# A change to a kernel

A Trainium2 kernel in Tile. Each change is traced through the code before it is run; then its result is given, and at the end why.

## The inputs

The reference program's inputs, by name, type and shape:

~~~text
x: float32 [4, 64, 64, 96]
L0_conv_in_proj_w: float32 [384, 96]
L0_conv_conv_w: float32 [192, 1, 3, 3]
L0_conv_conv_b: float32 [192]
L0_conv_x_proj_weight: float32 [4, 38, 192]
L0_conv_dt_projs_weight: float32 [4, 192, 6]
L0_conv_dt_projs_bias: float32 [4, 192]
L0_conv_A_logs: float32 [768, 16]
L0_conv_Ds: float32 [768]
L0_conv_ln_gamma: float32 [192]
L0_conv_ln_beta: float32 [192]
L0_conv_out_proj_w: float32 [96, 192]
L1_conv_in_proj_w: float32 [384, 96]
L1_conv_conv_w: float32 [192, 1, 3, 3]
L1_conv_conv_b: float32 [192]
L1_conv_x_proj_weight: float32 [4, 38, 192]
L1_conv_dt_projs_weight: float32 [4, 192, 6]
L1_conv_dt_projs_bias: float32 [4, 192]
L1_conv_A_logs: float32 [768, 16]
L1_conv_Ds: float32 [768]
L1_conv_out_norm_g: float32 [192]
L1_conv_out_norm_b: float32 [192]
L1_conv_out_proj_w: float32 [96, 192]
L2_attn_Wqkv: float32 [96, 288]
L2_attn_bqkv: float32 [288]
L2_attn_Wff: float32 [96, 96]
L2_attn_bff: float32 [96]
L2_ffn_W1: float32 [384, 96]
L2_ffn_b1: float32 [384]
L2_ffn_W2: float32 [96, 384]
L2_ffn_b2: float32 [96]
L3_attn_Wqkv: float32 [96, 288]
L3_attn_bqkv: float32 [288]
L3_attn_Wff: float32 [96, 96]
L3_attn_bff: float32 [96]
L3_ffn_W1: float32 [384, 96]
L3_ffn_b1: float32 [384]
L3_ffn_W2: float32 [96, 384]
L3_ffn_b2: float32 [96]
~~~

## The kernel

This version passes the check below. Lines that stand in the diff are not repeated here, as marked.

~~~python
from contextlib import ExitStack
import numpy as np
import concourse.bass as bass
import concourse.tile as tile
from concourse import mybir
from concourse._compat import with_exitstack
F32 = mybir.dt.float32
F16 = mybir.dt.float16
# ... lines 9 to 18 stand in the diff
E = 192
# ... lines 20 to 32 stand in the diff
LN_EXP = "natural_log_exp_and_others"
SQRT_HALF = 0.7071067811865476
def scan_view(t, k, c):
    part, half = t.ap[0], t.ap[1]
    if k == 0:
        off, steps = TC * c, (HW, 1)
    elif k == 1:
        off, steps = ROWS * c, (1, HW)
    elif k == 2:
        off, steps = L - 1 - TC * c, (-HW, -1)
# ... lines 43 to 48 stand in the diff
    return t.rearrange("p h (r w) -> p h r w", w=HW)
class Consts:
    def __init__(self, nc, pool, a):
        def load(name, shape):
# ... lines 53 to 316 stand in the diff
    wp = ctx.enter_context(tc.tile_pool(name="tw", bufs=1))
    raw_p = ctx.enter_context(tc.tile_pool(name="traw", bufs=2))
    big = ctx.enter_context(tc.tile_pool(name="tbig", bufs=2))
    cp = ctx.enter_context(tc.tile_pool(name="tchunk", bufs=3))
    p_a = ctx.enter_context(tc.tile_pool(name="tp_a", bufs=3, space=PSUM))
    p_h = ctx.enter_context(tc.tile_pool(name="tp_h", bufs=3, space=PSUM))
    p_kv = ctx.enter_context(tc.tile_pool(name="tp_kv", bufs=2, space=PSUM))
    def quantised(name, shape, back=False):
        raw = raw_p.tile(shape, F32, name="raw" + ("b" if back else ""))
        nc.sync.dma_start(raw, a[name])
        q = wp.tile(shape, FP8, name=name + "q")
        nc.vector.tensor_copy(q, raw, saturate=False)
        if not back:
            return q
        f = wp.tile(shape, F32, name=name + "f")
        nc.vector.tensor_copy(f, q)
        return f
    def load(name, shape, at=0):
        t = wp.tile([at + shape[0]] + shape[1:], F32, name=name)
        nc.sync.dma_start(t[at : at + shape[0]], a[name])
        return t
    ws = {}
    for pre in layers:
        ws[pre] = {
            "kv": load(pre + "attn_kv", [C + 1, 2 * C]),
            "q_t": load(pre + "attn_q_t", [C, C + 1]),
            "ff": load(pre + "attn_Wff", [C, C]),
            "bff": load(pre + "attn_bff", [1, C], at=C),
            "w1": quantised(pre + "ffn_W1", [C, HID]),
            "b1": quantised(pre + "ffn_b1", [128, NF], back=True),
            "w2": quantised(pre + "ffn_W2", [128, NF, C]),
            "b2": quantised(pre + "ffn_b2", [C, 1], back=True),
        }
    def layernorm(t, cut, out, **quant):
        mu = p_a.tile([128, TC], F32, name="pa")
        nc.tensor.matmul(mu[:C], cst.mean_c, t[:, cut], start=True, stop=True)
        tcn = cp.tile([C, TC], F32, name="tcn")
        nc.vector.tensor_tensor(tcn, mu[:C], t[:, cut], ALU.subtract)
        sq = cp.tile([C, TC], F32, name="sq")
        nc.scalar.activation(sq, tcn, AF.Square)
        var = p_a.tile([128, TC], F32, name="pa")
        nc.tensor.matmul(var[:C], cst.mean_c, sq, start=True, stop=True)
        ln = cp.tile([C, TC], F32, name="ln")
        r = cp.tile([C, TC], F32, name="r")
        neg_rsqrt(nc, cst, var[:C], ln, r, sq)
        nc.vector.tensor_tensor(out, tcn, r, ALU.mult, **quant)
    def attention(t, w):
        tn = big.tile([C + 1, L], F32, name="tn")
        nc.gpsimd.memset(tn[C : C + 1, :], 1.0)
        vk_ps = p_kv.tile([C, C], F32, name="vk_ps")
        for c in range(NC):
            layernorm(t, slice(c * TC, (c + 1) * TC), tn[:C, c * TC : (c + 1) * TC])
            for g in range(TC // 256):
                kv_ps = p_h.tile([128, TC], F32, name="ph")
                kv_ps = kv_ps[:, : 4 * C].rearrange("p (s m) -> p s m", s=2)
                first = c * TC + g * 256
                for s in range(2):
                    nc.tensor.matmul(
                        kv_ps[:, s],
                        tn[:, first + s * 128 : first + (s + 1) * 128],
                        w["kv"],
                        start=True,
                        stop=True,
                    )
                kv = cp.tile([128, 2, 2 * C], F32, name="kv")
                nc.scalar.copy(kv, kv_ps)
                for s in range(2):
                    nc.tensor.matmul(
                        vk_ps,
                        kv[:, s, C:],
                        kv[:, s, :C],
                        start=first + s == 0,
                        stop=first + 256 == L and s == 1,
                    )
        vk = cp.tile([C, C], F32, name="vk")
        nc.vector.tensor_tensor(vk, vk_ps, cst.mask, ALU.mult)
        m_ps = p_kv.tile([C, C], F32, name="vk_ps")
        nc.tensor.matmul(m_ps, vk, w["ff"], start=True, stop=True)
        m1 = cp.tile([C, C], F32, name="m1")
        nc.vector.tensor_copy(m1, m_ps)
        m_ps = p_kv.tile([C + 1, C], F32, name="vk_ps")
        nc.tensor.matmul(m_ps, w["q_t"], m1, start=True, stop=True)
        m2 = cp.tile([C + 1, C], F32, name="m2")
        nc.vector.tensor_copy(m2, m_ps)
        nc.vector.tensor_tensor(m2[C : C + 1], m2[C : C + 1], w["bff"][C : C + 1], ALU.add)
        for c in range(NC):
            cut = slice(c * TC, (c + 1) * TC)
            o = p_a.tile([128, TC], F32, name="pa")
            nc.tensor.matmul(o[:C], m2, tn[:, cut], start=True, stop=True)
            nc.vector.tensor_tensor(t[:, cut], t[:, cut], o[:C], ALU.add)
    def ffn(t, w):
        for c in range(NC):
            cut = slice(c * TC, (c + 1) * TC)
            xq = cp.tile([C, TC], FP8, name="xq")
            layernorm(t, cut, xq, saturate=False)
            h16 = cp.tile([128, NF, TC], F16, name="h16")
            for f in range(NF):
                h_ps = p_h.tile([128, TC], F32, name="ph")
                nc.tensor.matmul(
                    h_ps, w["w1"][:, f * 128 : (f + 1) * 128], xq, start=True, stop=True
                )
                nc.scalar.copy(h16[:, f], h_ps)
                nc.vector.tensor_scalar(
                    h16[:, f], h16[:, f], w["b1"][:, f : f + 1], 0.0, ALU.add, ALU.max
                )
            hq = cp.tile([128, NF, TC], FP8, name="hq")
            nc.vector.tensor_copy(hq, h16, saturate=False)
            o = p_a.tile([128, TC], F32, name="pa")
            for f in range(NF):
                nc.tensor.matmul(o[:C], w["w2"][:, f], hq[:, f], start=f == 0, stop=f == NF - 1)
            o16 = cp.tile([C, TC], F16, name="o16")
            nc.scalar.copy(o16, o[:C])
            nc.vector.tensor_scalar_add(o16, o16, w["b2"])
            nc.vector.tensor_tensor(t[:, cut], t[:, cut], o16, ALU.add)
# ... lines 431 to 437 stand in the diff
        nc.sync.dma_start(x_out[b], t)
def body(tc, a, out):
    nc = tc.nc
# ... lines 441 to 480 stand in the diff
        a[p + "kv"] = wb[:, C:]
        a[p + "q_t"] = wb[:, :C].T
        a[p + "Wff"] = i[p + "Wff"]
        a[p + "bff"] = i[p + "bff"][None]
        p = n + "ffn_"
        a[p + "W1"] = i[p + "W1"].T
        a[p + "b1"] = i[p + "b1"].reshape(NF, 128).T
        a[p + "W2"] = i[p + "W2"].T.reshape(NF, 128, C).transpose(1, 0, 2)
        a[p + "b2"] = i[p + "b2"][:, None]
    return {k: np.ascontiguousarray(v) for k, v in a.items()}
def kernel(**inputs):
    import concourse.bacc as bacc
    from concourse.bass_utils import run_bass_kernel_spmd as run
    inputs = {k: np.asarray(v) for k, v in inputs.items()}
    arrays = {f"in_{k}": v for k, v in {**laid_out(inputs), **constants()}.items()}
    nc = bacc.Bacc("TRN2", target_bir_lowering=False, num_devices=1)
    a = {
        k[3:]: nc.dram_tensor(k, v.shape, mybir.dt.from_np(v.dtype), kind="ExternalInput").ap()
        for k, v in arrays.items()
    }
    out = nc.dram_tensor("out", (B, C, L), F32, kind="ExternalOutput").ap()
    with tile.TileContext(nc) as tc:
# ... lines 503 to 506 stand in the diff
~~~

## The check

Each version is built for the chip and then run in the instruction-level simulator with its race detector on. The run must end, and the outputs must be finite and agree with the reference within bounds. A version can fail by a data race, a semaphore race, a deadlock, NaN or inf, wrong values, a read of memory that it has not written, or a refusal by the build. The simulator fills memory that was never written with NaN and refuses most reads of bytes that still belong to an earlier tile. Tile gives a tile its slot at its first write; tiles of one tag take their slots in the order in which the code first writes them, while other ready work may be reordered; a deadlock over slots is found when the kernel is built.

## Change 1, to the kernel above

~~~diff
--- before.py
+++ after.py
@@ -9,10 +9,10 @@
 FP8 = mybir.dt.float8e5
 AF = mybir.ActivationFunctionType
 ALU = mybir.AluOpType
-AX = mybir.AxisListType
 PSUM = bass.MemoryType.PSUM
 DRAM = bass.MemoryType.DRAM
 B = 4
+NP = B // 2
 HW = 64
 L = HW * HW
 C = 96
@@ -20,13 +20,14 @@
 NS = 16
 R = 6
 K = 4
+G = 2 * K
 PAD = HW + 2
 TC = 512
 NC = L // TC
 ROWS = TC // HW
-EG = 8
-NJ = C // EG
-JG = 4
+EB = 24
+NEB = E // EB
+XD = 2 * NS + R + 1
 HID = 384
 NF = HID // 128
 EPS = 1e-5
@@ -43,6 +44,8 @@
     else:
         off, steps = L - 1 - ROWS * c, (-1, -HW)
     return bass.AP(t.tensor, t.offset + off, [part, half, [steps[0], ROWS], [steps[1], HW]])
+def view(t, off, *dims):
+    return bass.AP(t.tensor, t.offset + off, [t.ap[0]] + [list(d) for d in dims])
 def rows(t):
     if len(t.shape) == 2:
         return t.rearrange("p (r w) -> p r w", w=HW)
@@ -53,264 +56,470 @@
             t = pool.tile(shape, F32, name=name)
             nc.sync.dma_start(t, a[name])
             return t
-        self.rep = load("rep", [C, NJ, 128])
-        self.sel = load("sel", [128, C + NJ - 1])
+        self.rep = load("rep", [128, 128])
+        self.perm = load("perm", [128, K, 128])
+        self.gmask = load("gmask", [128, G])
         self.group = load("group", [C, C])
         self.mask = load("mask", [C, C])
-        self.mean_e = pool.tile([C, C], F32, name="mean_e")
-        nc.vector.memset(self.mean_e, 1.0 / E)
+        self.one_row = load("one_row", [XD, 1])
         self.mean_c = pool.tile([C, C], F32, name="mean_c")
         nc.vector.memset(self.mean_c, 1.0 / C)
         self.eps = pool.tile([128, 1], F32, name="eps")
         nc.vector.memset(self.eps, EPS)
-        self.one = pool.tile([128, 1], F32, name="one")
-        nc.vector.memset(self.one, 1.0)
 def neg_rsqrt(nc, cst, var, ln, r, sq):
-    nc.scalar.activation(ln, var, AF.Ln, bias=cst.eps[:C])
+    nc.scalar.activation(ln, var, AF.Ln, bias=cst.eps[: var.shape[0]])
     nc.scalar.activation(r, ln, AF.Exp, scale=-0.5)
     nc.scalar.activation(sq, r, AF.Square, scale=SQRT_HALF)
     nc.vector.scalar_tensor_tensor(sq, var, EPS, sq, ALU.add, ALU.mult)
     nc.vector.scalar_tensor_tensor(r, sq, 1.5, r, ALU.subtract, ALU.mult)
-@with_exitstack
-def ssm_layer(ctx: ExitStack, tc, cst, a, pre, x_in, x_out):
-    nc = tc.nc
-    wp = ctx.enter_context(tc.tile_pool(name=pre + "w", bufs=1))
-    big = ctx.enter_context(tc.tile_pool(name=pre + "big", bufs=1))
-    cp = ctx.enter_context(tc.tile_pool(name=pre + "chunk", bufs=1))
-    sp = ctx.enter_context(tc.tile_pool(name=pre + "scan", bufs=4))
-    small = ctx.enter_context(tc.tile_pool(name=pre + "small", bufs=2))
-    dp = ctx.enter_context(tc.tile_pool(name=pre + "dram", bufs=3, space=DRAM))
-    p_da = ctx.enter_context(tc.tile_pool(name=pre + "p_da", bufs=3, space=PSUM))
-    p_y = ctx.enter_context(tc.tile_pool(name=pre + "p_y", bufs=2, space=PSUM))
-    p_two = ctx.enter_context(tc.tile_pool(name=pre + "p_two", bufs=1, space=PSUM))
-    p_one = ctx.enter_context(tc.tile_pool(name=pre + "p_one", bufs=1, space=PSUM))
-    in_w = wp.tile([C, 2 * E], F32, name="in_w")
-    nc.sync.dma_start(in_w, a[pre + "in_proj_w"])
-    taps = wp.tile([C, 9, E], F32, name="taps")
-    nc.sync.dma_start(taps, a[pre + "conv_w"].unsqueeze(0).broadcast_to([C, 9, E]))
-    conv_b = wp.tile([C, 2], F32, name="conv_b")
-    nc.sync.dma_start(conv_b, a[pre + "conv_b"])
-    dt_b = wp.tile([C, K, 2], F32, name="dt_b")
-    nc.sync.dma_start(dt_b, a[pre + "dt_projs_bias"])
-    ds_k = wp.tile([C, 2, K], F32, name="ds_k")
-    nc.sync.dma_start(ds_k, a[pre + "Ds"])
-    gam = wp.tile([C, 2], F32, name="gam")
-    nc.sync.dma_start(gam, a[pre + "gamma"])
-    bet = wp.tile([C, 2], F32, name="bet")
-    nc.sync.dma_start(bet, a[pre + "beta"])
-    out_w = wp.tile([C, 2, C], F32, name="out_w")
-    nc.sync.dma_start(out_w, a[pre + "out_proj_w"])
-    a_col = wp.tile([128, K, 2, NJ], F32, name="a_col")
-    nc.sync.dma_start(a_col, a[pre + "A_logs"])
-    xp_t = wp.tile([C, K, 2, R + 2 * NS], F32, name="xp_t")
-    nc.sync.dma_start(xp_t, a[pre + "x_proj_t"])
-    xp_dt = wp.tile([R, K, E], F32, name="xp_dt")
-    nc.sync.dma_start(xp_dt, a[pre + "x_proj_dt"])
-    dt_w = wp.tile([R, K, E], F32, name="dt_w")
-    nc.sync.dma_start(dt_w, a[pre + "dt_projs_weight"])
-    nc.vector.tensor_tensor(
-        taps, taps, in_w[:, :E].unsqueeze(1).broadcast_to([C, 9, E]), ALU.mult
-    )
-    nc.scalar.activation(a_col, a_col, AF.Exp)
-    nc.vector.tensor_scalar_mul(a_col, a_col, -1.0)
-    ds = wp.tile([C, 2], F32, name="ds")
-    nc.vector.tensor_reduce(ds, ds_k, AX.X, ALU.add)
-    bc_w = wp.tile([C, K, 2, 2, 128], F32, name="bc_w")
-    dl_w = wp.tile([C, K, 2, E], F32, name="dl_w")
-    for k in range(K):
+class Phase:
+    def __init__(self, pre, pair, x_in, x_out):
+        self.pre, self.pair, self.x_in, self.x_out = pre, pair, x_in, x_out
+class Scans:
+    def __init__(self, tc, ctx, cst, a):
+        nc = self.nc = tc.nc
+        self.tc, self.cst, self.a = tc, cst, a
+        def pool(name, bufs, **space):
+            return ctx.enter_context(tc.tile_pool(name=name, bufs=bufs, **space))
+        self.dram = pool("stage", 2, space=DRAM)
+        self.keep = pool("keep", 2)
+        self.units = pool("units", 2)
+        self.p_a = pool("p_a", 2, space=PSUM)
+        self.p_y = pool("p_y", 2, space=PSUM)
+        self.p_bg = pool("p_bg", 2, space=PSUM)
+    def bank(self):
+        return self.p_bg.tile([128, TC], F32, name="bg")
+    def prepare(self, ph):
+        nc, cst, a, pre = self.nc, self.cst, self.a, ph.pre
+        ph.gs = self.keep.tile([C, 2, 2], F32, name="gs", bufs=3)
+        ph.delta = [self.dram.tile([G, E, TC], F32, name="delta", bufs=2 * NC) for _ in range(NC)]
+        ph.du = [self.dram.tile([G, E, TC], F32, name="du", bufs=2 * NC) for _ in range(NC)]
+        ph.bc = [self.dram.tile([G, 2 * NS, TC], F32, name="bc", bufs=2 * NC) for _ in range(NC)]
+        ph.ud = self.dram.tile([C, 2, HW, 2, 64], F32, name="ud")
+        ph.y = self.dram.tile([G, 64, NEB, 8, 8, EB], F32, name="y")
+        x = ph.x_in[ph.pair]
+        with self.tc.tile_pool(name="prep", bufs=1) as wp:
+            def load(name, shape, at=0):
+                t = wp.tile([at + shape[0]] + shape[1:], F32, name=name)
+                nc.sync.dma_start(t[at:], a[pre + name])
+                return t
+            xp = load("x_proj", [C, K, 2, XD])
+            dt_w = load("dt_w", [R + 1, K, E], at=2 * NS)
+            conv_b = load("conv_b", [C, 2])
+            ds = load("Ds", [C, 2, K])
+            dsum = wp.tile([C, 2], F32, name="dsum")
+            nc.vector.tensor_reduce(dsum, ds, mybir.AxisListType.X, ALU.add)
+            yield
+            st = wp.tile([C, 2, 8, 6], F32, name="st")
+            with self.tc.tile_pool(name="stats", bufs=2) as rp:
+                for hl in range(8):
+                    raw = rp.tile([C, 8, 2, 64], F32, name="raw")
+                    nc.sync.dma_start(raw, x[:, hl * 8 : hl * 8 + 8])
+                    for i in range(2):
+                        nc.vector.bn_stats(st[:, i, hl], raw[:, :, i])
+                    yield
+            for i in range(2):
+                mv = wp.tile([C, 2], F32, name="mv")
+                nc.vector.bn_aggr(mv, st[:, i].rearrange("p c s -> p (c s)"))
+                ps = self.bank()
+                nc.tensor.matmul(ps[:C, :1], cst.group, mv[:, 0:1], start=True, stop=True)
+                gs = ph.gs[:, i]
+                nc.vector.tensor_copy(gs[:, 0:1], ps[:C, :1])
+                d = wp.tile([C, 1], F32, name="d")
+                nc.vector.tensor_tensor(d, mv[:, 0:1], gs[:, 0:1], ALU.subtract)
+                nc.vector.scalar_tensor_tensor(d, d, d, mv[:, 1:2], ALU.mult, ALU.add)
+                ps = self.bank()
+                nc.tensor.matmul(ps[:C, :1], cst.group, d, start=True, stop=True)
+                ln = wp.tile([C, 2], F32, name="ln")
+                neg_rsqrt(nc, cst, ps[:C, :1], ln[:, 0:1], gs[:, 1:2], ln[:, 1:2])
+                nc.vector.tensor_scalar_mul(gs[:, 1:2], gs[:, 1:2], -1.0)
+                yield
+            for i in range(2):
+                xc = wp.tile([C, 2, L], F32, name="xc")
+                yield from self.convolve(ph, i, x, xc, conv_b, dsum)
+                with self.tc.tile_pool(name="steps", bufs=2) as sp:
+                    for c in range(NC):
+                        for k in range(K):
+                            yield from self.steps(ph, sp, xc, xp, dt_w, i, k, c)
+    def convolve(self, ph, i, x, xc, conv_b, dsum):
+        nc, a, pre = self.nc, self.a, ph.pre
+        with self.tc.tile_pool(name="conv", bufs=1) as cp:
+            in_w = cp.tile([C, E], F32, name="in_w")
+            nc.sync.dma_start(in_w, a[pre + "in_proj_w"][:, :E])
+            taps = cp.tile([C, 9, E], F32, name="taps")
+            nc.sync.dma_start(taps, a[pre + "conv_w"].unsqueeze(0).broadcast_to([C, 9, E]))
+            nc.vector.tensor_tensor(
+                taps, taps, in_w.unsqueeze(1).broadcast_to([C, 9, E]), ALU.mult
+            )
+            xn = cp.tile([C, PAD, PAD], F32, name="xn")
+            for edge in (xn[:, 0, :], xn[:, PAD - 1, :], xn[:, 1 : PAD - 1, 0], xn[:, 1 : PAD - 1, PAD - 1]):
+                nc.vector.memset(edge, 0.0)
+            for hl in range(8):
+                raw = cp.tile([C, 8, 8, 8], F32, name="rawi", bufs=2)
+                nc.sync.dma_start(
+                    raw.rearrange("c a h w -> c a (h w)"), x[:, hl * 8 : hl * 8 + 8, i]
+                )
+                yield
+                nc.vector.tensor_scalar(
+                    view(xn, (1 + hl) * PAD + 1, (1, 8), (8 * PAD, 8), (8, 8)),
+                    raw,
+                    ph.gs[:, i, 0:1],
+                    ph.gs[:, i, 1:2],
+                    ALU.subtract,
+                    ALU.mult,
+                )
+            for c in range(NC):
+                for h in range(2):
+                    yield
+                    ps = self.bank()
+                    for tap in range(9):
+                        dy, dx = divmod(tap, 3)
+                        nc.tensor.matmul(
+                            rows(ps[:C]),
+                            taps[:, tap, h * C : (h + 1) * C],
+                            xn[:, ROWS * c + dy : ROWS * (c + 1) + dy, dx : dx + HW],
+                            start=tap == 0,
+                            stop=tap == 8,
+                        )
+                    nc.scalar.activation(
+                        xc[:, h, c * TC : (c + 1) * TC], ps[:C], AF.Silu, bias=conv_b[:, h : h + 1]
+                    )
+            for h in range(2):
+                yield
+                xu = cp.tile([C, PAD, PAD], F32, name="xn")
+                for hl in range(8):
+                    nc.scalar.activation(
+                        view(xu, hl * 512, (64, 8), (8, 8), (1, 8)),
+                        view(xc, h * L + hl * HW, (1, 8), (8 * HW, 8), (8, 8)),
+                        AF.Copy,
+                        scale=dsum[:, h : h + 1],
+                    )
+                nc.sync.dma_start(ph.ud[:, h, :, i], view(xu, 0, (64, HW), (1, 64)))
+    def steps(self, ph, sp, xc, xp, dt_w, i, k, c):
+        nc, cst = self.nc, self.cst
+        g = 2 * k + i
+        u = scan_view(xc, k, c)
+        ps = self.bank()
         for h in range(2):
-            nc.vector.tensor_copy(
-                bc_w[:, k, h].rearrange("p m (n e) -> p (m n) e", e=EG),
-                xp_t[:, k, h, R:].unsqueeze(2).broadcast_to([C, 2 * NS, EG]),
-            )
-            ps = p_one.tile([128, TC], F32, name="ps1")
+            nc.tensor.matmul(rows(ps[:XD]), xp[:, k, h], u[:, h], start=h == 0, stop=h == 1)
+        xd = sp.tile([XD, TC], F32, name="xd")
+        nc.scalar.activation(xd, ps[:XD], AF.Identity, bias=cst.one_row)
+        yield
+        nc.sync.dma_start(ph.bc[c][g], xd[: 2 * NS])
+        delta = sp.tile([C, 2, TC], F32, name="dl")
+        raw = []
+        for m in range(2):
+            ps = self.bank()
             nc.tensor.matmul(
-                ps[:C, :E], xp_dt[:, k, h * C : (h + 1) * C], dt_w[:, k, :], start=True, stop=True
-            )
-            nc.scalar.copy(dl_w[:, k, h], ps[:C, :E])
-    stats_of = {}
-    def conv(b):
-        xn = big.tile([C, PAD, PAD], F32, name="xn")
-        nc.gpsimd.memset(xn[:, 0, :], 0.0)
-        nc.gpsimd.memset(xn[:, PAD - 1, :], 0.0)
-        nc.gpsimd.memset(xn[:, 1 : PAD - 1, 0], 0.0)
-        nc.gpsimd.memset(xn[:, 1 : PAD - 1, PAD - 1], 0.0)
-        st = small.tile([C, NC, 6], F32, name="st")
-        for c in range(NC):
-            mid = xn[:, 1 + ROWS * c : 1 + ROWS * (c + 1), 1 : 1 + HW]
-            nc.sync.dma_start(mid, rows(x_in[b, :, c * TC : (c + 1) * TC]))
-            nc.vector.bn_stats(st[:, c, :], mid)
-        mv = small.tile([C, 2], F32, name="mv")
-        nc.vector.bn_aggr(mv, st.rearrange("p c s -> p (c s)"))
-        ps = p_one.tile([128, TC], F32, name="ps1")
-        nc.tensor.matmul(ps[:C, :1], cst.group, mv[:, 0:1], start=True, stop=True)
-        gs = small.tile([C, 2], F32, name="gs", bufs=3)
-        nc.vector.tensor_copy(gs[:, 0:1], ps[:C, :1])
-        d = small.tile([C, 1], F32, name="d")
-        nc.vector.tensor_tensor(d, mv[:, 0:1], gs[:, 0:1], ALU.subtract)
-        nc.vector.scalar_tensor_tensor(d, d, d, mv[:, 1:2], ALU.mult, ALU.add)
-        ps = p_one.tile([128, TC], F32, name="ps1")
-        nc.tensor.matmul(ps[:C, :1], cst.group, d, start=True, stop=True)
-        ln = small.tile([C, 2], F32, name="ln")
-        neg_rsqrt(nc, cst, ps[:C, :1], ln[:, 0:1], gs[:, 1:2], ln[:, 1:2])
-        nc.vector.tensor_scalar_mul(gs[:, 1:2], gs[:, 1:2], -1.0)
-        stats_of[b] = gs
-        for c in range(NC):
-            mid = xn[:, 1 + ROWS * c : 1 + ROWS * (c + 1), 1 : 1 + HW]
-            nc.vector.tensor_scalar(mid, mid, gs[:, 0:1], gs[:, 1:2], ALU.subtract, ALU.mult)
-        xc = big.tile([C, 2, L], F32, name="xc")
-        for c in range(NC):
+                ps[:C], dt_w[2 * NS :, k, m * C : (m + 1) * C], xd[2 * NS :], start=True, stop=True
+            )
+            raw.append(ps)
+        yield
+        for m in range(2):
+            nc.scalar.activation(delta[:, m], raw[m][:C], AF.Softplus)
+        yield
+        du = sp.tile([C, 2, TC], F32, name="du_sb")
+        nc.vector.tensor_tensor(rows(du), rows(delta), u, ALU.mult)
+        nc.sync.dma_start(ph.delta[c][g].rearrange("(h q) t -> q h t", h=2), delta)
+        yield
+        nc.sync.dma_start(ph.du[c][g].rearrange("(h q) t -> q h t", h=2), du)
+    def start_phase(self, ph):
+        nc = self.nc
+        ph.a_col = self.keep.tile([128, E], F32, name="a_col")
+        nc.sync.dma_start(ph.a_col, self.a[ph.pre + "A_logs"])
+        nc.scalar.activation(ph.a_col, ph.a_col, AF.Exp)
+        nc.vector.tensor_scalar_mul(ph.a_col, ph.a_col, -1.0)
+        ph.carry = self.keep.tile([128, E], F32, name="carry")
+    def start_chunk(self, ph, c):
+        nc = self.nc
+        if c == 0:
+            self.start_phase(ph)
+        ph.b = self.units.tile([128, TC], F32, name="b")
+        nc.sync.dma_start(ph.b, ph.bc[c][:, :NS])
+        ph.c_next = self.units.tile([128, TC], F32, name="c", bufs=1)
+        nc.sync.dma_start(ph.c_next, ph.bc[c][:, NS:])
+    def weights(self, ph):
+        ph.cw = []
+        for l1 in range(4):
+            cw = self.units.tile([128, 32, 4 * G], F32, name="cw", bufs=4)
+            for t in range(4):
+                b, m = divmod(t, 2)
+                self.nc.gpsimd.tensor_tensor(
+                    view(cw, t, (256, 4), (32, 8), (4, G)),
+                    view(ph.c_next, 256 * b + 64 * l1 + 8 * m, (16, 4), (1, 8), (0, G)),
+                    view(self.cst.gmask, 0, (0, 4), (0, 8), (1, G)),
+                    ALU.mult,
+                )
+            ph.cw.append(cw)
+    class Unit:
+        def __init__(self, ph, c, eb):
+            self.ph, self.c, self.eb = ph, c, eb
+    def load(self, u):
+        nc, ph = self.nc, u.ph
+        u.h = self.units.tile([128, EB, TC], F32, name="h")
+        u.dl = []
+        for s in range(EB // 8):
+            dl = self.units.tile([128, 2, TC], F32, name="dlt", bufs=2)
+            src = ph.delta[u.c].rearrange("g (i r) t -> r g i t", r=4)
+            first = (u.eb * EB + s * 8) // 4
+            for r in range(4):
+                nc.sync.dma_start(dl[32 * r : 32 * r + G], src[r, :, first : first + 2])
+            u.dl.append(dl)
+            for q in range(2):
+                e = s * 8 + q * 4
+                at = u.eb * EB + e
+                nc.sync.dma_start(
+                    u.h[:, e : e + 4].rearrange("p e t -> p (e t)"),
+                    ph.du[u.c][:, at : at + 4]
+                    .rearrange("g e t -> g (e t)")
+                    .unsqueeze(1)
+                    .broadcast_to([G, NS, 4 * TC]),
+                )
+    def times_b(self, u):
+        b = u.ph.b
+        for q in range(EB // 4):
+            h = u.h[:, 4 * q : 4 * q + 4]
+            self.nc.gpsimd.tensor_tensor(h, h, b.unsqueeze(1).broadcast_to([128, 4, TC]), ALU.mult)
+    def scan(self, u, n):
+        nc, ph = self.nc, u.ph
+        a = self.p_a.tile([128, 2, TC], F32, name="a")
+        for j in range(2):
+            e = 2 * n + j
+            part = slice(32 * (e % 4), 32 * (e % 4) + G)
+            nc.tensor.matmul(
+                a[:, j], self.cst.rep[part], u.dl[e // 8][part, (e % 8) // 4], start=True, stop=True
+            )
+        for j in range(2):
+            at = u.eb * EB + 2 * n + j
+            nc.scalar.activation(a[:, j], a[:, j], AF.Exp, scale=ph.a_col[:, at : at + 1])
+        for j in range(2):
+            e = 2 * n + j
+            at = u.eb * EB + e
+            nc.vector.tensor_tensor_scan(
+                u.h[:, e],
+                a[:, j],
+                u.h[:, e],
+                0.0 if u.c == 0 else ph.carry[:, at : at + 1],
+                ALU.mult,
+                ALU.add,
+            )
+        if n == EB // 2 - 1 and u.c < NC - 1:
+            at = u.eb * EB
+            nc.scalar.copy(ph.carry[:, at : at + EB], u.h[:, :, TC - 1])
+    def contract(self, u, q):
+        nc, ph = self.nc, u.ph
+        l1, half = divmod(q, 2)
+        y = self.p_y.tile([128, TC], F32, name="y_ps")
+        for s in range(4):
+            l2 = half * 4 + s
+            for j in range(4):
+                nc.tensor.matmul(
+                    y[32 * j : 32 * j + 32, s * 4 * EB : (s + 1) * 4 * EB],
+                    u.cw[l1][:, 8 * j + l2],
+                    view(u.h, 64 * l1 + 16 * j + l2, (256, 2), (8, 2), (TC, EB)),
+                    start=True,
+                    stop=True,
+                )
+        if half == 0:
+            u.d = self.units.tile([128, 4, 8, EB], F32, name="d")
+        nc.scalar.copy(
+            u.d[:, :, half * 4 : half * 4 + 4].rearrange("p t l e -> p l t e"),
+            y[:, : 16 * EB].rearrange("p (l t e) -> p l t e", l=4, t=4),
+        )
+        if half == 0:
+            return
+        for t in range(4):
+            b, m = divmod(t, 2)
+            dst = ph.y[:, u.c * 8 : u.c * 8 + 8, u.eb, 4 * b + l1].rearrange(
+                "g (j m) l e -> m j g (l e)", m=2
+            )[m]
+            nc.sync.dma_start(dst, u.d[t::4, t].rearrange("p l e -> p (l e)"))
+    def finish(self, ph):
+        nc, cst, a, pre = self.nc, self.cst, self.a, ph.pre
+        x, x_out = ph.x_in[ph.pair], ph.x_out[ph.pair]
+        with self.tc.tile_pool(name="fin", bufs=1) as fp:
+            in_w = fp.tile([C, E], F32, name="in_w")
+            nc.sync.dma_start(in_w, a[pre + "in_proj_w"][:, E:])
+            out_w = fp.tile([C, 2, C], F32, name="out_w")
+            nc.sync.dma_start(out_w, a[pre + "out_proj_w"])
+            gam = fp.tile([128, E], F32, name="gam")
+            nc.sync.dma_start(gam, a[pre + "gamma"].broadcast_to([128, E]))
+            bet = fp.tile([128, E], F32, name="bet")
+            nc.sync.dma_start(bet, a[pre + "beta"].broadcast_to([128, E]))
+            for hp in range(4):
+                for wb in range(2):
+                    yield from self.finish_slice(ph, fp, x, x_out, in_w, out_w, gam, bet, hp, wb)
+    def finish_slice(self, ph, fp, x, x_out, in_w, out_w, gam, bet, hp, wb):
+        nc, cst = self.nc, self.cst
+        s = fp.tile([128, 8, E], F32, name="s")
+        ud = fp.tile([C, 2, 8, 128], F32, name="ud_f")
+        xs = fp.tile([C, 8, 128], F32, name="xs")
+        for hi in range(2):
+            at = (2 * hp + hi) * 8 + 4 * wb
+            nc.sync.dma_start(
+                ud[:, :, 4 * hi : 4 * hi + 4],
+                ph.ud[:, :, at : at + 4].rearrange("c h a i p -> c h a (i p)"),
+            )
+            nc.sync.dma_start(
+                xs[:, 4 * hi : 4 * hi + 4], x[:, at : at + 4].rearrange("c a i p -> c a (i p)")
+            )
+        for eh in range(2):
+            ys = []
+            for k in range(K):
+                h0, w0 = (2 * hp, 4 * wb) if k < 2 else (6 - 2 * hp, 4 - 4 * wb)
+                n1, f1, n2, f2 = (2, h0, 4, w0) if k % 2 == 0 else (4, w0, 2, h0)
+                t = fp.tile([128, n1, NEB // 2, n2 * EB], F32, name="yk", bufs=5)
+                for i in range(2):
+                    for l in range(n1):
+                        nc.sync.dma_start(
+                            t[64 * i : 64 * i + 64, l],
+                            ph.y[
+                                2 * k + i, :, eh * 4 : eh * 4 + 4, f1 + l, f2 : f2 + n2
+                            ].rearrange("p b l e -> p b (l e)"),
+                        )
+                ys.append(t)
+                yield
+            for hi in range(2):
+                ps = self.bank()
+                for k, t in enumerate(ys):
+                    s1, s2 = NEB // 2 * (4 if k % 2 == 0 else 2) * EB, EB
+                    sh, sw = (s1, s2) if k % 2 == 0 else (s2, s1)
+                    off = hi * sh if k < 2 else (1 - hi) * sh + 3 * sw
+                    sb = (4 if k % 2 == 0 else 2) * EB
+                    nc.tensor.matmul(
+                        ps[:, : 4 * C].rearrange("p (w b e) -> p w b e", w=4, b=NEB // 2),
+                        cst.perm[:, k],
+                        view(t, off, (sw if k < 2 else -sw, 4), (sb, NEB // 2), (1, EB)),
+                        start=k == 0,
+                        stop=False,
+                    )
+                for w in range(4):
+                    nc.tensor.matmul(
+                        ps[:, w * C : (w + 1) * C],
+                        ud[:, eh, 4 * hi + w],
+                        cst.perm[:C, 0, :C],
+                        start=False,
+                        stop=w == 3,
+                    )
+                nc.scalar.copy(
+                    s[:, 4 * hi : 4 * hi + 4, eh * C : (eh + 1) * C],
+                    ps[:, : 4 * C].rearrange("p (w e) -> p w e", w=4),
+                )
+                yield
+        st = fp.tile([128, 8, 6], F32, name="st_f")
+        mv = fp.tile([128, 8, 2], F32, name="mv_f")
+        for i in range(8):
+            nc.vector.bn_stats(st[:, i], s[:, i])
+            nc.vector.bn_aggr(mv[:, i], st[:, i])
+        yield
+        ln = fp.tile([128, 8], F32, name="ln_f")
+        r = fp.tile([128, 8], F32, name="r_f")
+        sq = fp.tile([128, 8], F32, name="sq_f")
+        neg_rsqrt(nc, cst, mv[:, :, 1], ln, r, sq)
+        nc.vector.tensor_scalar_mul(r, r, -1.0)
+        yield
+        for i in range(8):
+            nc.vector.tensor_scalar(
+                s[:, i], s[:, i], mv[:, i, 0:1], r[:, i : i + 1], ALU.subtract, ALU.mult
+            )
+        yield
+        nc.vector.tensor_tensor(s, s, gam.unsqueeze(1).broadcast_to([128, 8, E]), ALU.mult)
+        nc.vector.tensor_tensor(s, s, bet.unsqueeze(1).broadcast_to([128, 8, E]), ALU.add)
+        xm = fp.tile([C, 8, 128], F32, name="xm")
+        for i in range(2):
+            cut = (slice(None), slice(None), slice(64 * i, 64 * i + 64))
+            nc.vector.tensor_scalar(
+                xm[cut], xs[cut], ph.gs[:, i, 0:1], ph.gs[:, i, 1:2], ALU.subtract, ALU.mult
+            )
+        yield
+        z = fp.tile([128, 8, E], F32, name="z")
+        for two in range(4):
+            ps = self.bank()
+            for q in range(2):
+                nc.tensor.matmul(
+                    ps[:, q * E : (q + 1) * E], xm[:, 2 * two + q], in_w, start=True, stop=True
+                )
+            nc.scalar.activation(
+                z[:, 2 * two : 2 * two + 2].rearrange("p w e -> p (w e)"), ps[:, : 2 * E], AF.Silu
+            )
+            yield
+        nc.vector.tensor_tensor(s, s, z, ALU.mult)
+        yield
+        for hi in range(2):
+            yt = fp.tile([C, 2, TC], F32, name="yt")
             for h in range(2):
-                ps = p_one.tile([128, TC], F32, name="ps1")
-                for tap in range(9):
-                    dy, dx = divmod(tap, 3)
+                ps = self.bank()
+                for w in range(4):
                     nc.tensor.matmul(
-                        rows(ps[:C]),
-                        taps[:, tap, h * C : (h + 1) * C],
-                        xn[:, ROWS * c + dy : ROWS * (c + 1) + dy, dx : dx + HW],
-                        start=tap == 0,
-                        stop=tap == 8,
+                        ps[:C, w * 128 : (w + 1) * 128],
+                        s[:, 4 * hi + w, h * C : (h + 1) * C],
+                        cst.perm[:, 0],
+                        start=True,
+                        stop=True,
                     )
-                nc.scalar.activation(
-                    xc[:, h, c * TC : (c + 1) * TC], ps[:C], AF.Silu, bias=conv_b[:, h : h + 1]
-                )
-        return xc
-    def chunk_inputs(xc, k, c):
-        u = scan_view(xc, k, c)
-        bc_ps = p_two.tile([128, 2, TC], F32, name="ps2")
-        for m in range(2):
+                nc.scalar.copy(yt[:, h], ps[:C])
+                yield
+            o = self.bank()
             for h in range(2):
-                nc.tensor.matmul(
-                    rows(bc_ps[:, m]), bc_w[:, k, h, m], u[:, h], start=h == 0, stop=h == 1
-                )
-        bc = cp.tile([128, 2, TC], F32, name="bc", bufs=2)
-        nc.scalar.copy(bc, bc_ps)
-        raw = p_two.tile([128, 2, TC], F32, name="ps2")
-        for m in range(2):
-            for h in range(2):
-                nc.tensor.matmul(
-                    rows(raw[:C, m]),
-                    dl_w[:, k, h, m * C : (m + 1) * C],
-                    u[:, h],
-                    start=h == 0,
-                    stop=h == 1,
-                )
-        top = cp.tile([C, 2, TC], F32, name="t0")
-        e = cp.tile([C, 2, TC], F32, name="t1")
-        ln = cp.tile([C, 2, TC], F32, name="t2")
-        w = cp.tile([C, 2, TC], F32, name="t3")
-        for m in range(2):
-            nc.scalar.activation(top[:, m], raw[:C, m], AF.Relu, bias=dt_b[:, k, m : m + 1])
-            nc.scalar.activation(e[:, m], raw[:C, m], AF.Abs, bias=dt_b[:, k, m : m + 1])
-        nc.scalar.activation(e, e, AF.Exp, scale=-1.0)
-        nc.scalar.activation(ln, e, AF.Ln, bias=cst.one[:C])
-        nc.scalar.activation(w, e, AF.Identity, bias=cst.one[:C])
-        nc.vector.scalar_tensor_tensor(w, w, -1.0, e, ALU.add, ALU.subtract)
-        nc.gpsimd.tensor_tensor(ln, ln, w, ALU.subtract)
-        delta = cp.tile([C, 2, TC], F32, name="delta", bufs=2)
-        nc.gpsimd.tensor_tensor(delta, top, ln, ALU.add)
-        du = cp.tile([C, 2, TC], F32, name="du")
-        for h in range(2):
-            nc.vector.tensor_tensor(rows(du[:, h]), rows(delta[:, h]), u[:, h], ALU.mult)
-        scratch = dp.tile([2, C, TC], F32, name="scratch")
-        nc.sync.dma_start(scratch.rearrange("h q t -> q h t"), du)
-        return bc, delta, scratch
-    def scan_chunk(k, c, bc, delta, scratch, carry, xc, y):
-        src = scratch.rearrange("h (e j) t -> h e j t", j=NJ)
-        for h in range(2):
-            y_ps = p_y.tile([128, TC], F32, name="y_ps")
-            for j in range(NJ):
-                if j % JG == 0:
-                    dur = cp.tile([128, JG, TC], F32, name="dur", bufs=3)
-                    nc.sync.dma_start(
-                        dur.rearrange("p j t -> p (j t)"),
-                        src[h, :, j : j + JG, :]
-                        .rearrange("e j t -> e (j t)")
-                        .unsqueeze(0)
-                        .broadcast_to([NS, EG, JG * TC]),
-                    )
-                da = p_da.tile([128, TC], F32, name="da")
-                nc.tensor.matmul(da, cst.rep[:, j], delta[:, h], start=True, stop=True)
-                nc.scalar.activation(da, da, AF.Exp, scale=a_col[:, k, h, j : j + 1])
-                st = sp.tile([128, TC], F32, name="st")
-                nc.vector.tensor_tensor(st, dur[:, j % JG], bc[:, 0], ALU.mult)
-                col = carry[:, h, j : j + 1]
-                nc.vector.tensor_tensor_scan(
-                    st, da, st, 0.0 if c == 0 else col, ALU.mult, ALU.add
-                )
-                if c < NC - 1:
-                    nc.scalar.copy(col, st[:, TC - 1 : TC])
-                nc.vector.tensor_tensor(st, st, bc[:, 1], ALU.mult)
-                nc.tensor.matmul(
-                    y_ps[:C],
-                    cst.sel[:, NJ - 1 - j : NJ - 1 - j + C],
-                    st,
-                    start=j == 0,
-                    stop=j == NJ - 1,
-                )
-            to = scan_view(y, k, c)[:, h]
-            if k == 0:
-                nc.vector.scalar_tensor_tensor(
-                    to, scan_view(xc, k, c)[:, h], ds[:, h : h + 1], rows(y_ps[:C]), ALU.mult, ALU.add
-                )
-            else:
-                nc.vector.tensor_tensor(to, to, rows(y_ps[:C]), ALU.add)
-    def finish(b, xc, y):
-        gs = stats_of.pop(b)
-        for c in range(NC):
-            cut = slice(c * TC, (c + 1) * TC)
-            xr = cp.tile([C, TC], F32, name="xr", bufs=2)
-            nc.sync.dma_start(xr, x_in[b, :, cut])
-            nc.vector.tensor_scalar(xr, xr, gs[:, 0:1], gs[:, 1:2], ALU.subtract, ALU.mult)
-            z_ps = p_two.tile([128, 2, TC], F32, name="ps2")
-            for h in range(2):
-                nc.tensor.matmul(
-                    z_ps[:C, h], in_w[:, E + h * C : E + (h + 1) * C], xr, start=True, stop=True
-                )
-            nc.scalar.activation(xc[:, :, cut], z_ps[:C], AF.Silu)
-        for c in range(NC):
-            cut = slice(c * TC, (c + 1) * TC)
-            xr = cp.tile([C, TC], F32, name="xr", bufs=2)
-            nc.sync.dma_start(xr, x_in[b, :, cut])
-            mu = p_one.tile([128, TC], F32, name="ps1")
-            for h in range(2):
-                nc.tensor.matmul(mu[:C], cst.mean_e, y[:, h, cut], start=h == 0, stop=h == 1)
-            yc = cp.tile([C, 2, TC], F32, name="t0")
-            for h in range(2):
-                nc.vector.tensor_tensor(yc[:, h], mu[:C], y[:, h, cut], ALU.subtract)
-            sq = cp.tile([C, 2, TC], F32, name="t1")
-            nc.scalar.activation(sq, yc, AF.Square)
-            var = p_one.tile([128, TC], F32, name="ps1")
-            for h in range(2):
-                nc.tensor.matmul(var[:C], cst.mean_e, sq[:, h], start=h == 0, stop=h == 1)
-            ln = cp.tile([C, 2, TC], F32, name="t2")
-            r = cp.tile([C, 2, TC], F32, name="t3")
-            neg_rsqrt(nc, cst, var[:C], ln[:, 0], r[:, 0], ln[:, 1])
-            for h in range(2):
-                nc.vector.scalar_tensor_tensor(
-                    yc[:, h], yc[:, h], gam[:, h : h + 1], r[:, 0], ALU.mult, ALU.mult
-                )
-                nc.vector.scalar_tensor_tensor(
-                    yc[:, h], yc[:, h], bet[:, h : h + 1], xc[:, h, cut], ALU.add, ALU.mult
-                )
-            o = p_y.tile([128, TC], F32, name="y_ps")
-            for h in range(2):
-                nc.tensor.matmul(o[:C], out_w[:, h], yc[:, h], start=h == 0, stop=h == 1)
-            nc.vector.tensor_tensor(xr, xr, o[:C], ALU.add)
-            nc.scalar.dma_start(x_out[b, :, cut], xr)
-    for b in range(B):
-        xc = conv(b)
-        y = big.tile([C, 2, L], F32, name="y")
-        steps = [(k, c) for k in range(K) for c in range(NC)]
-        ahead = chunk_inputs(xc, *steps[0])
-        for i, (k, c) in enumerate(steps):
-            now = ahead
-            if i + 1 < len(steps):
-                ahead = chunk_inputs(xc, *steps[i + 1])
-            if c == 0:
-                carry = small.tile([128, 2, NJ], F32, name="carry")
-            scan_chunk(k, c, *now, carry, xc, y)
-        finish(b, xc, y)
+                nc.tensor.matmul(o[:C], out_w[:, h], yt[:, h], start=h == 0, stop=h == 1)
+            xo = fp.tile([C, TC], F32, name="xo")
+            nc.vector.tensor_tensor(
+                xo, o[:C], xs[:, 4 * hi : 4 * hi + 4].rearrange("c w p -> c (w p)"), ALU.add
+            )
+            at = (2 * hp + hi) * 8 + 4 * wb
+            nc.sync.dma_start(
+                x_out[:, at : at + 4].rearrange("c a i p -> c (a i p)"), xo
+            )
+            yield
+    def run(self, phases):
+        def behind(p):
+            if p > 0:
+                yield from self.finish(phases[p - 1])
+            if p + 1 < len(phases):
+                yield from self.prepare(phases[p + 1])
+        units = [
+            self.Unit(ph, c, eb) for ph in phases for c in range(NC) for eb in range(NEB)
+        ]
+        per = NC * NEB
+        slots = EB // 2
+        def fetch(u):
+            if u.eb == 0:
+                self.start_chunk(u.ph, u.c)
+            self.load(u)
+            self.times_b(u)
+        for _ in self.prepare(phases[0]):
+            pass
+        fetch(units[0])
+        self.weights(units[0].ph)
+        rate = 1.5
+        due = 0.0
+        rest = iter(())
+        for at, u in enumerate(units):
+            for n in range(slots):
+                self.scan(u, n)
+                if n == 0:
+                    u.cw = u.ph.cw if u.eb or at == 0 else None
+                if at and n < 8:
+                    self.contract(units[at - 1], n)
+                if n == 8 and at and u.eb == 0:
+                    self.weights(u.ph)
+                    u.cw = u.ph.cw
+                if n == 8 and at + 1 < len(units):
+                    if (at + 2) % per == 1 % per:
+                        for _ in rest:
+                            pass
+                    fetch(units[at + 1])
+                if n == 8 and at % per == 0:
+                    rest = behind(at // per)
+                    due = 0.0
+                due += rate
+                while due >= 1.0:
+                    next(rest, None)
+                    due -= 1.0
+        for q in range(8):
+            self.contract(units[-1], q)
+        for _ in self.finish(phases[-1]):
+            pass
 @with_exitstack
 def token_layers(ctx: ExitStack, tc, cst, a, layers, x_in, x_out):
     nc = tc.nc
@@ -431,7 +640,7 @@
     nc.scalar.preload_act_table_set(LN_EXP)
     for b in range(B):
         t = big.tile([C, L], F32, name="t")
-        nc.sync.dma_start(t, x_in[b])
+        nc.sync.dma_start(t.rearrange("c (a p) -> c a p", p=64), x_in[b // 2, :, :, b % 2])
         for pre in layers:
             attention(t, ws[pre])
             ffn(t, ws[pre])
@@ -441,40 +650,51 @@
     with ExitStack() as ctx:
         cst = Consts(nc, ctx.enter_context(tc.tile_pool(name="const", bufs=1)), a)
         dram = ctx.enter_context(tc.tile_pool(name="dram", bufs=1, space=DRAM))
-        x1 = dram.tile([B, C, L], F32, name="x1")
-        x2 = dram.tile([B, C, L], F32, name="x2")
-        ssm_layer(tc, cst, a, "L0_", a["x"], x1)
-        ssm_layer(tc, cst, a, "L1_", x1, x2)
+        x1 = dram.tile([NP, C, HW, 2, 64], F32, name="x1")
+        x2 = dram.tile([NP, C, HW, 2, 64], F32, name="x2")
+        phases = [Phase("L0_", p, a["x"], x1) for p in range(NP)]
+        phases += [Phase("L1_", p, x1, x2) for p in range(NP)]
+        with ExitStack() as inner:
+            Scans(tc, inner, cst, a).run(phases)
         token_layers(tc, cst, a, ["L2_", "L3_"], x2, out)
 def constants():
     p = np.arange(128)
     q = np.arange(C)
-    chan = (p % EG) * NJ
-    rep = (q[:, None, None] == chan[None, None, :] + np.arange(NJ)[None, :, None])
-    sel = np.arange(C + NJ - 1)[None, :] == (chan + NJ - 1)[:, None]
+    rep = (p[:, None] % 32 == p[None, :] // NS).astype(np.float32)
+    gmask = p[:, None] // NS == np.arange(G)[None, :]
+    image, hi, lo = p // 64, p // 8 % 8, p % 8
+    perm = np.stack(
+        [
+            p[None, :] == (64 * image + i)[:, None]
+            for i in (8 * hi + lo, 8 * lo + hi, 63 - 8 * hi - lo, 63 - 8 * lo - hi)
+        ],
+        axis=1,
+    )
     group = (q[:, None] // 3 == q[None, :] // 3) / 3.0
     mask = (q[:, None] // 16 == q[None, :] // 16) * 0.25
-    named = {"rep": rep, "sel": sel, "group": group, "mask": mask}
+    one_row = (np.arange(XD) == XD - 1)[:, None]
+    named = {"rep": rep, "gmask": gmask, "perm": perm, "group": group, "mask": mask, "one_row": one_row}
     return {k: np.ascontiguousarray(v.astype(np.float32)) for k, v in named.items()}
 def laid_out(i):
-    a = {"x": i["x"].reshape(B, L, C).transpose(0, 2, 1)}
+    x = i["x"].reshape(NP, 2, 8, 8, 8, 8, C)
+    a = {"x": x.transpose(0, 6, 3, 5, 1, 2, 4).reshape(NP, C, HW, 2, 64)}
     for n, gamma, beta in (("L0_", "ln_gamma", "ln_beta"), ("L1_", "out_norm_g", "out_norm_b")):
         p = n + "conv_"
         a[n + "in_proj_w"] = i[p + "in_proj_w"].T
         a[n + "conv_w"] = i[p + "conv_w"].reshape(E, 9).T
         a[n + "conv_b"] = i[p + "conv_b"].reshape(2, C).T
-        a[n + "dt_projs_bias"] = i[p + "dt_projs_bias"].reshape(K, 2, C).transpose(2, 0, 1)
         a[n + "Ds"] = i[p + "Ds"].reshape(K, 2, C).transpose(2, 1, 0)
-        a[n + "gamma"] = i[p + gamma].reshape(2, C).T
-        a[n + "beta"] = i[p + beta].reshape(2, C).T
+        a[n + "gamma"] = i[p + gamma][None]
+        a[n + "beta"] = i[p + beta][None]
         a[n + "out_proj_w"] = i[p + "out_proj_w"].T.reshape(2, C, C).transpose(1, 0, 2)
-        a[n + "A_logs"] = (
-            i[p + "A_logs"].reshape(K, 2, EG, NJ, NS).transpose(4, 2, 0, 1, 3).reshape(128, K, 2, NJ)
-        )
+        logs = i[p + "A_logs"].reshape(K, 1, E, NS).transpose(0, 1, 3, 2)
+        a[n + "A_logs"] = np.broadcast_to(logs, (K, 2, NS, E)).reshape(128, E)
         xp = i[p + "x_proj_weight"]
-        a[n + "x_proj_t"] = xp.reshape(K, R + 2 * NS, 2, C).transpose(3, 0, 2, 1)
-        a[n + "x_proj_dt"] = xp[:, :R].transpose(1, 0, 2)
-        a[n + "dt_projs_weight"] = i[p + "dt_projs_weight"].transpose(2, 0, 1)
+        xp = np.concatenate([xp[:, R:], xp[:, :R], np.zeros((K, 1, E), xp.dtype)], axis=1)
+        a[n + "x_proj"] = xp.reshape(K, XD, 2, C).transpose(3, 0, 2, 1)
+        bias = i[p + "dt_projs_bias"].reshape(K, 1, E)
+        dt_w = np.concatenate([i[p + "dt_projs_weight"].transpose(0, 2, 1), bias], axis=1)
+        a[n + "dt_w"] = dt_w.transpose(1, 0, 2)
     for n in ("L2_", "L3_"):
         p = n + "attn_"
         wb = np.concatenate([i[p + "Wqkv"], i[p + "bqkv"][None]], axis=0)
@@ -503,4 +723,5 @@
         body(tc, a, out)
     r = run(nc, [arrays], core_ids=[0])
     got = r.results[0]["out"]
-    return got.transpose(0, 2, 1).reshape(B, HW, HW, C)
+    got = got.reshape(B, C, 8, 8, 8, 8)
+    return got.transpose(0, 4, 2, 5, 3, 1).reshape(B, HW, HW, C)
~~~

### Trace

1. Hunks in order.
- Header: `NP`, `G=8`, `EB=24`, `NEB=8`, `XD=39` replace the old tiling constants. `view` builds raw access patterns.
- `Consts`: new `rep`, `perm`, `gmask`, `one_row`; `mean_e` and `one` go. `neg_rsqrt` slices `eps` by the shape of `var`.
- `ssm_layer` becomes `Scans`, with pools `stage` (DRAM), `keep`, `units`, PSUM `p_a`, `p_y`, `p_bg`, and scoped `prep`, `stats`, `conv`, `steps`, `fin`.
- `run` interleaves scans, contractions and a background generator.
- `token_layers`, `body`, `constants`, `laid_out` and the return use a permuted pixel layout.

2. PSUM. `a` is [128,2,512] F32, 4 KiB, so two banks times two buffers is 4; `y_ps` 2; `bg` 2. The sum is exactly 8, and `inner` closes before the token pools open.

3. SBUF, per partition in bytes, padded to 32.
- Constants: 512+2048+32+384+384+32+384+32 = 3808.
- `keep`: 1536+1536+96 = 3168.
- `units`: `h` 98304, `b` 4096, `c` 2048, `cw` 16384, `dlt` 8192, `d` 6144 = 135168. Subtotal 142144.
- `prep`: `x_proj` 1248, `dt_w` 3072, `xc` 32768, `st` 384, six small tiles 192 = 37664.
- `conv`: 768+6912+17440+4096 = 29216.
- The total is 209024. The Trainium skill's SBUF page gives 224 less 16 KiB, about 208 KiB, so about 3,800 bytes remain. `fin` needs about 53 KB and never coexists with `prep`. It fits, narrowly.

4. Do three `dlt` tiles over `bufs=2` lock up? For unit 0, dl0 and dl1 take the slots, and dl2's first write waits for dl0's readers, the matmuls of n=0..3. Those need dl0, `h` elements 0..7 (loaded before dl2 in code order), `times_b` q=0,1 and `a` slots freed by earlier scans. None waits for dl2. At a middle unit, `fetch` at n=8 puts dl0' in dl1's slot (last read n=7), dl1' in dl2's slot (read n=8..11) and dl2' in dl0' after the next unit's n=3. Scans 9..11 need only dl2 and an `h` already loaded. On GpSimd, `times_b` q=4,5 stands behind q=0,1, which the early scans need. No cycle forms.

5. `h` has two buffers. At n=8 of unit `at`, the new `h` needs that of `at-1` freed. `contract(units[at-1], n)` runs for n=0..7, before it. The last unit is contracted after the loop. Closed by `if at and n < 8`.

6. Is `u.cw` ever None when read? With `eb==0`, n=0 sets None, then n=8 calls `weights` and sets `u.cw = u.ph.cw`; the read comes one unit later. Four new `cw` tiles need the old four freed, and the last reader is the contraction at n=7. `c` with one buffer is rewritten by `fetch` at eb=7, long after `weights` read it at eb=0.

7. The contraction index. `cw` column 4g+t holds C at 256b+64·l1+8m+16j+l2, masked by g. The moving view starts at 64·l1+16j+l2 with steps 256, 8, TC; its largest time is 448+63 = 511. Output partition is 32j+4g+t and the column is (b,m,e), so the diagonal t=t' is wanted. `u.d[t::4, t]` selects it as (j,g), and the destination order `m j g (l e)` agrees. The four j blocks lie in different quadrants of one bank. Each `start=True` clears bits, not data, and no piece accumulates.

8. That matmul writes [32,96] from a moving operand of free shape 2×2×24. The counts agree (96). Whether the builder wants equal shapes is not shown; no printed line refuses it.

9. `rep`: row 32r+g feeds output partitions 16g..16g+15. Stationary and moving slices both start at 32·(e%4), at most 96, and the Trainium skill's TensorE page lists 96 among the legal row positions. The two j results of one tile land in separate banks, so the two row tiles of one `a` tile do not share one.

10. `dlt` is written only at partitions 32r..32r+7. The reads use the same `part` and index `(e % 8) // 4`, matching e=4i+r. No NaN rows enter.

11. `steps`: `x_proj` rows are 32 for B and C, 6 for dt, one zero row; `one_row` adds 1 at row 38. `xd[32:39]` against `dt_w[32:39]` contracts 7 rows from partition 32; rows 0..31 of `dt_w` are never read. At most two `bg` banks are live: the first is freed by the Identity activation. Then `AF.Softplus` replaces the hand-built form. It is a new function name; the Trainium skill neither lists nor excludes it, and says the back end places table loads.

12. Convolution: the four edge memsets and eight `view(xn, (1 + hl) * PAD + 1, ...)` writes cover all 66×66. `xu` reuses tag `xn`; its eight writes cover 0..4095, just what the DMA reads.

13. Phase order. Behind phase p, `finish(p-1)` precedes `prepare(p+1)`. Phase 2 reads `x1[0]`, written by finish of phase 0; phase 3 reads `x1[1]` after finish of phase 1. At `at+1` divisible by 64 the generator is drained before `fetch`. `y` and `ud` of phase p are read before phase p+2 writes theirs. `gs` has three buffers.

14. Carry: chunk 0 uses 0.0. Later chunks read the columns copied at n=11 of the same `eb`, eight units earlier.

15. `finish_slice`. For k=2, hp=0, wb=0: h0=6, w0=4, offset (1-hi)·sh+3·sw with step -sw, so the reversed rows and columns are met. For k=3, p=8(7-wh)+(7-hh) maps to 8hh+wh through 63-8lo-hi. k=1 swaps strides: s1=192, s2=24, sb=48. The first matmul has `start=k == 0` over all 384 columns and 128 partitions, so the later ones add. `mv` from 192 elements and `r` negated give the same sign as the old pair of negations. The residual is raw `xs`, as before.

16. Layout: `x` becomes (pair, C, hl·8+wl, image, hh·8+wh), the last hunk inverts it, and the token layers treat tokens symmetrically.

17. Added GpSimd work touches SBUF only. `tensor_tensor_scan` has one PSUM tensor input. Strided DMAs step partitions only in dim 0.

18. Weighing. No ordering, slot or index fault was found. The riskiest new access is dl2's write over dl0, closed by the scans of n=0..3 not depending on it. Left over are build matters: the uneven matmul shapes, the Softplus function and the margin of about 3,800 bytes. The forecast is a pass.

Verdict before the run: it passes the check (chance of passing: 66 in 100).

### Result

The version passed the check. It also gave the right result on a Trainium2 chip.

## Why change 1 passed

A near version produced NaN or inf:

~~~text
NonfiniteError: y_121 has 384 nan elements, 3.125%
~~~

From that version to this one:

~~~diff
--- before.py
+++ after.py
@@ -496,7 +496,4 @@
         rest = iter(())
         for at, u in enumerate(units):
-            if at % per == 0:
-                rest = behind(at // per)
-                due = 0.0
             for n in range(slots):
                 self.scan(u, n)
@@ -513,4 +510,7 @@
                             pass
                     fetch(units[at + 1])
+                if n == 8 and at % per == 0:
+                    rest = behind(at // per)
+                    due = 0.0
                 due += rate
                 while due >= 1.0:
~~~

The fragile place is the hand-over of `ph.y` across a phase boundary. The last unit of phase p-1 is contracted by `self.contract(units[at - 1], n)` only at n = 0..7 of the next phase's first unit, and each odd q issues the DMAs for one `l1`. `finish(p - 1)` reads `ph.y`, so it must be traced after q = 7. `if n == 8 and at % per == 0:` starts `behind` there; the rule comes from the code.

The near version created `behind` before the loop over `n`. With `rate` 1.5 the eighth `next` falls at n = 5. It traces the `eh` = 1, k = 1 reads, `l` = 0..3, while `l1` = 3 is stored only at n = 7. No write of the last unit's `l1` = 3 part stands before the `l` = 3 read, so nothing could order it.

The count in the message fits. One such DMA reads 64 x 4 x 48 = 12288 elements. The missing part is eight rows of chunk 7 times 48 values of `eb` = 7, 384 in all, or 3.125%. That `y_121` is the tile `ph.y` is likely, from its name and this count; which of the early reads was reported is not named.

The trace in hindsight. The decisive step is 13, which orders `finish(p-1)` before `prepare(p+1)` but never sets the last contractions before the first `ph.y` read. Step 5 has the needed fact, contractions at n=0..7, and uses it only for `h`. Step 18 therefore names `dl2` as the riskiest access, not the `ph.y` hand-over. The result settles the doubts of steps 3, 8 and 11: the margin of about 3,800 bytes fits, the uneven matmul shapes build, and Softplus agrees with the reference. The chip run gave the right result too. No step rested on a left-out line.

To carry over. When a kernel runs one unit's output stage inside the next unit's loop, list the last trip that writes a DRAM tile and check that the consumer of the whole tile is started after that trip, above all at phase boundaries.
